# A change to a kernel

A Trainium2 kernel in raw Bass. Each change is traced through the code before it is run; then its result is given, and at the end why.

## The inputs

From the reference program:

~~~python
kernel_name = 'mk_conv_preact_d2_conv_nchw128_67c502'
_drawn_inputs = setup_inputs
def setup_inputs(seed: int = 0):
    np.random.seed(seed)
    _w = jnp.asarray
    def _rec_inputs():
        import jax
        import jax.numpy as jnp
        _gk = jax.random.key(seed)
        x = -0.000125 + 0.9999 * jax.random.normal(jax.random.fold_in(_gk, 1), (16, 128, 128, 128), jnp.float32)
        return x
    x = _rec_inputs()
    def _L0_conv_setup():
        import jax, jax.numpy as jnp
        import numpy as np
        key = jax.random.key(seed)
        k1, k2 = jax.random.split(key)
        x = jax.random.normal(k1, (16, 128, 128, 128), dtype=jnp.float32)
        weight = jax.random.normal(k2, (128, 128, 3, 3), dtype=jnp.float32)
        return {'x': x, 'weight': weight}
    _L0_conv_all = _L0_conv_setup()
    _L0_conv_in = {k: v for k, v in _L0_conv_all.items() if k in ('weight', )}
    del _L0_conv_all
    def _L1_conv_setup():
        import jax, jax.numpy as jnp
        import numpy as np
        key = jax.random.key(seed)
        k1, k2 = jax.random.split(key)
        z_e = jax.random.normal(k1, (32, 128, 64, 64), dtype=jnp.float32)
        embedding = jax.random.normal(k2, (512, 128), dtype=jnp.float32)
        return {'z_e': z_e, 'embedding': embedding}
    _L1_conv_all = _L1_conv_setup()
    _L1_conv_in = {k: v for k, v in _L1_conv_all.items() if k in ('embedding', )}
    del _L1_conv_all
    return {
        "x": x,
        "L0_conv_weight": _L0_conv_in["weight"],
        "L1_conv_embedding": _L1_conv_in["embedding"],
    }
def setup_inputs(seed=0):
    import zlib
    import numpy as np
    out = dict(_drawn_inputs(seed))
    spreads = {}
    factors = {}
    for name, (base, spread) in spreads.items():
        noise = np.random.default_rng([zlib.crc32(name.encode()), seed]).standard_normal(out[name].shape)
        drawn = base * np.exp(spread * noise) if base else spread * noise
        out[name] = jnp.asarray(drawn.astype(out[name].dtype))
    for name, factor in factors.items():
        out[name] = (out[name] * factor).astype(out[name].dtype)
    return out
~~~

## The kernel

This version passes the check below. Parts that the changes do not touch are left out, as marked.

~~~python
from contextlib import ExitStack
import numpy as np
import concourse.bass as bass
from concourse import mybir
F32 = mybir.dt.float32
F16 = mybir.dt.float16
I32 = mybir.dt.int32
U32 = mybir.dt.uint32
ALU = mybir.AluOpType
ACT = mybir.ActivationFunctionType
AX = mybir.AxisListType
P = 128
IMGS, H, W = 16, 128, 128
CODES = 512
BLOCKS = CODES // P
TAPS = 9
SEGS = 4
KW = 3
PROW = 2
COUPLES = 2 * PROW
ROWS = 4
CH = ROWS * W
TILES = CH // P
CPI = H // ROWS
PPI = CPI // 2
PAIRS = IMGS * PPI
HALO = 2
GROUP = 4
EPS = 1e-5
L_STAT = PPI + 1
L_LOAD = L_STAT + 1
L_VQZ = PPI + 1
L_VQ = L_VQZ + 1
L_OUT = L_VQ + 1
RING = L_LOAD + L_VQ + 2
ZS = 64.0
WS = 256.0
C_ID, C_GRP, C_CODE = 0, P, 2 * P
C_ALL = 2 * P + BLOCKS
def constants():
    c = np.zeros((P, C_ALL), np.float32)
    c[:, C_ID:C_ID + P] = np.eye(P)
    c[:, C_GRP:C_GRP + P] = np.kron(np.eye(P // GROUP), np.full((GROUP, GROUP), 1.0 / GROUP))
    c[:, C_CODE:C_CODE + BLOCKS] = np.arange(P)[:, None] + P * np.arange(BLOCKS)[None, :]
    return c
def walk(eng, pair, gn):
    def span(lo, hi, on):
        with eng.Fori(lo, hi) as t:
            pair(t, on)
    front = {"stats1"}
    conv = {"stats1", "convz", "conv", "end"}
    full = conv | {"vqz", "vq", "idx0", "idx1", "out0", "out1"}
    pair(-L_STAT, front)
    with eng.Fori(1, L_STAT - 1) as i:
        pair(i - L_STAT, front)
    gn(1, 0, -1)
    pair(-1, {"stats1", "convz"}, first=True)
    pair(0, conv - {"end"})
    pair(1, conv)
    span(2, 15, conv)
    gn(1, 1, 15)
    pair(15, conv, first=True)
    pair(16, conv)
    gn(2, 0, 17)
    pair(17, conv | {"vqz"})
    pair(18, conv | {"vqz", "vq", "idx1"})
    pair(19, full)
    span(20, 31, full)
    with eng.Fori(1, IMGS - 2) as j:
        gn(1, j + 1, PPI * j + 15)
        pair(PPI * j + 15, full, first=True)
        pair(PPI * j + 16, full)
        gn(2, j, PPI * j + 17)
        with eng.Fori(PPI * j + 17, PPI * j + 31) as t:
            pair(t, full)
    late = full - {"stats1"}
    j = IMGS - 2
    gn(1, j + 1, PPI * j + 15)
    pair(PPI * j + 15, late, first=True)
    pair(PPI * j + 16, late)
    gn(2, j, PPI * j + 17)
    span(PPI * j + 17, PPI * j + 31, late)
    pair(PAIRS - 1, late - {"convz"})
    tail = {"vqz", "vq", "idx0", "idx1", "out0", "out1"}
    pair(PAIRS, tail | {"end"})
    gn(2, IMGS - 1, PAIRS + 1)
    span(PAIRS + 1, PAIRS + L_VQZ, tail)
    pair(PAIRS + L_VQZ, tail - {"vqz"})
    pair(PAIRS + L_VQ, {"idx0", "out0", "out1"})
def program(nc, x, weight, embedding, const, out):
    ctx = ExitStack()
    with ctx:
        def sb(name, shape, dt=F32):
            return ctx.enter_context(nc.sbuf_tensor(name, shape, dt))
        def pb(name, shape, dt=F32):
            return ctx.enter_context(nc.psum_tensor(name, shape, dt))
        def sem(name):
            return ctx.enter_context(nc.semaphore(name))
# ... lines 99 to 106 left out
        t32 = [sb(f"t32{k}", [P, COUPLES, W + HALO]) for k in range(2)]
        th = sb("th", [P, 2, SEGS, COUPLES, W + HALO], F16)
        m1 = sb("m1", [P, COUPLES, W])
# ... lines 110 to 118 left out
        stat = [None, sb("stat1", [P, 2, PPI, 1]), sb("stat2", [P, 2, PPI, 1])]
        neg_shift = [None, sb("neg_shift1", [P, 1]), sb("neg_shift2", [P, 1])]
        next_shift = sb("next_shift", [P, 1])
        gn_ab = [None, sb("gn_ab1", [P, 2]), sb("gn_ab2", [P, 2])]
        gt = sb("gt", [P, 16])
        small = sb("small", [P, 16])
        conv_scale = small[:, 0:1]
        code_scale = small[:, 1:2]
# ... lines 127 to 146 left out
        ps_code = pb("ps_code", [P, CH])
        ps_gn = ps_idx
# ... lines 149 to 151 left out
        stat_done = [None, sem("stat1_done"), sem("stat2_done")]
        zb_done = sem("zb_done")
        t32_done = sem("t32_done")
        thi_done = sem("thi_done")
        th_done = sem("th_done")
        seg_done = sem("seg_done")
        m1_done = sem("m1_done")
        xm_done = sem("xm_done")
        x1_done = sem("x1_done")
        shift_done = sem("shift_done")
        z32v_done = sem("z32v_done")
# ... lines 163 to 169 left out
        row_done = sem("row_done")
        onehot_done = sem("onehot_done")
        code_done = sem("code_done")
        out_done = sem("out_done")
        gn_dve = sem("gn_dve")
        gn_pe = sem("gn_pe")
        gn_act = sem("gn_act")
        gn_ready = [None, sem("gn_ready1"), sem("gn_ready2")]
        in_const, in_w, in_e = sem("in_const"), sem("in_w"), sem("in_e")
        su_dve = sem("su_dve")
        su_pe = sem("su_pe")
        su_pool = sem("su_pool")
        GN_DVE = 16
        GN_MEANS, GN_DIST, GN_VAR = 5, 8, 9
        xv = x.rearrange("b c (k h r) w -> c b k h (r w)", h=2, r=ROWS)
        ov = out.rearrange("b c (k h r) w -> c b k h (r w)", h=2, r=ROWS)
        def pixels(pair):
            return ring[:, pair % RING, :, :, :].rearrange("p c e w -> p (c e w)")
        def slot(pair, h):
            return pixels(pair)[:, h * CH:(h + 1) * CH]
        def rows(pair, e):
            return ring[:, pair % RING, :, e, :]
        d = [zb[:, 2 * (i // 2):2 * (i // 2) + 2 * COUPLES, :].rearrange(
            "p (k e) w -> p k e w", e=2)[:, :, i % 2, :] for i in range(4)]
        seg_input = [(d[1], d[2], ALU.add), (d[2], d[1], ALU.subtract),
                     (d[0], d[2], ALU.subtract), (d[1], d[3], ALU.subtract)]
        def couples(ps):
            return ps[:, :].rearrange("p (k w) -> p k w", w=W)
        def gn_turn(k, m):
            if isinstance(m, int) and (k, m) in ((1, 0), (2, IMGS - 1)):
                return 0 if k == 1 else 2 * m + 1
            return 2 * m - 1 if k == 1 else 2 * m + 2
        def hold(eng, s, value):
            if not isinstance(value, int):
                value = eng.to_reg(value)
                eng.wait_ge(in_const, 16)
            eng.wait_ge(s, value)
        block = ctx.enter_context(nc.Block())
        @block.sync
        def _(sp):
            sp.dma_start(cst[:, :], const).then_inc(in_const, 16)
            sp.dma_start(w_nat.rearrange("p a b -> p (a b)"),
                         weight.rearrange("o c i j -> o (c i j)")).then_inc(in_w, 16)
            sp.dma_start(e_nat, embedding.rearrange("(b k) c -> k b c", k=P)).then_inc(in_e, 16)
            def load(p, h):
                if not (isinstance(p, int) and p == 0):
                    sp.wait_ge(loaded[h], 16 * p)
                sp.dma_start(slot(p, h), xv[:, p // PPI, p % PPI, h, :]).then_inc(loaded[h], 16)
            def store(p, h):
                values = 2 * p + h + 1, 16 * p
                if not isinstance(p, int):
                    values = [sp.to_reg(n) for n in values]
                sp.wait_ge(out_done, values[0])
                if not (isinstance(p, int) and p == 0):
                    sp.wait_ge(stored[h], values[1])
                sp.dma_start(ov[:, p // PPI, p % PPI, h, :], slot(p, h)).then_inc(stored[h], 16)
            for p in range(L_LOAD - L_STAT):
                for h in range(2):
                    load(p, h)
            def pair(t, on, first=False):
                for h in range(2):
                    if "stats1" in on and not (isinstance(t, int) and t + L_LOAD >= PAIRS):
                        if "reuse" in on:
                            sp.wait_ge(stored[h], 16 * (t + L_LOAD - RING + 1))
                        load(t + L_LOAD, h)
                    if f"out{h}" in on:
                        store(t - L_OUT, h)
            walk_loads(sp, pair, lambda: sp.wait_ge(su_dve, SU_DONE))
            for h in range(2):
                sp.wait_ge(stored[h], 16 * PAIRS)
        @block.scalar
        def _(act):
            def gn(k, m, t):
                turn = gn_turn(k, m)
                hold(act, gn_dve, GN_DVE * turn + GN_VAR)
                nc.scalar.activation(gt[:, 6:7], gt[:, 5:6], ACT.Sqrt).then_inc(gn_act, 1)
            def shift1(p):
                hold(act, loaded[0], 16 * (p + 1))
                nc.scalar.mul(neg_shift[1][:, :], pixels(p)[:, 0:1], -1.0).then_inc(shift_done, 1)
                hold(act, shift_done, p // PPI + 1)
            def stats(k, p, last):
                for k0, p0 in last:
                    hold(act, stat_done[k0], 2 * (p0 + 1))
                for n, func in enumerate((ACT.Identity, ACT.Square)):
                    nc.scalar.activation(junk[n][:, :], pixels(p), func, bias=neg_shift[k][:, :],
                                         accum_out=stat[k][:, n, p % PPI, :]
                                         ).then_inc(stat_done[k], 1)
            def row(t, h):
                if f"idx{h}" in row.on:
                    w = 2 * (t - L_VQ) + h - 1
                    hold(act, idx_spread, w + 1)
                    if not (isinstance(t, int) and w < 2):
                        hold(act, onehot_done, w - 1)
                    nc.scalar.copy(idx_row[1 - h][:, :], ps_idx[:, :]).then_inc(row_done, 1)
# ... lines 264 to 286 left out
            def hi(t, s):
                n = SEGS * (t + 1) + s
                hold(act, t32_done, n + 1)
                if not (isinstance(t, int) and t < 0):
                    hold(act, seg_done, n - SEGS + 1)
                nc.scalar.copy(th[:, 0, s, :, :], t32[s % 2][:, :, :]).then_inc(thi_done, 1)
            def z_vq(t, h):
                c = 2 * (t - L_VQZ) + h
                hold(act, gn_ready[2], (t - L_VQZ) // PPI + 1)
                if not (isinstance(t, int) and c < 2):
                    hold(act, zv_done, c - 1)
                nc.scalar.activation(z32v[h][:, :], slot(t - L_VQZ, h), ACT.Identity,
                                     bias=gn_ab[2][:, 1:2], scale=gn_ab[2][:, 0:1]
                                     ).then_inc(z32v_done, 1)
            def hi_vq(t, h):
                c = 2 * (t - L_VQZ) + h
                if not (isinstance(t, int) and c < 2):
                    hold(act, score_done, TILES * (c - 1))
                hold(act, z32v_done, c + 1)
                nc.scalar.copy(zv[h][:, 0, :], z32v[h][:, :]).then_inc(zhv_done, 1)
            def pair(t, on, first=False):
                row.on = on
                if "convz" in on:
                    z_halo(t, first)
                if "convz" in on:
                    z_rows(t, first)
                row(t, 0)
                if "conv" in on:
                    hold(act, seg_done, SEGS * t + 1)
                    if not (isinstance(t, int) and t < 1):
                        hold(act, xm_done, 2 * t)
                    nc.scalar.mul(m1[:, :, :], couples(ps_m[0]), conv_scale).then_inc(m1_done, 1)
                if "convz" in on:
                    hi(t, 0)
                if "end" in on:
                    hold(act, x1_done, 4 * t)
                    if "vqz" in on:
                        hold(act, gn_ready[2], (t - 1) // PPI)
                    stats(2, t - 1, [(1, t - 1 + L_STAT)] if "stats1" in on
                          else [(1, PAIRS - 1), (2, t - 2)])
                if "vqz" in on:
                    z_vq(t, 0)
                if "convz" in on:
                    hi(t, 1)
                if "vqz" in on:
                    hi_vq(t, 0)
                row(t, 1)
                if "convz" in on:
                    hi(t, 2)
                if "stats1" in on:
                    p = t + L_STAT
                    if first:
                        shift1(p)
                    for h in range(2):
                        hold(act, loaded[h], 16 * (p + 1))
                    stats(1, p, [(2, t - 1)] if "end" in on else
                          [] if isinstance(p, int) and p == 0 else [(1, p - 1)])
                if "vqz" in on:
                    z_vq(t, 1)
                    hi_vq(t, 1)
                if "convz" in on:
                    hi(t, 3)
            shift1(0)
            walk(act, pair, gn)
        @block.gpsimd
        def _(pool):
            pool.wait_ge(su_dve, SU_EMAX)
            nc.gpsimd.partition_all_reduce(small[:, 9:10], small[:, 8:9], P,
                                           bass.bass_isa.ReduceOp.max).then_inc(su_pool, 1)
            def transform(t, s):
                p = t + 1
                if s == 0:
                    hold(pool, zb_done, 3 * (p + 1))
                n = SEGS * p + s
                if not (isinstance(n, int) and n < 2):
                    hold(pool, th_done, n - 1)
                a, b, op = seg_input[s]
                nc.gpsimd.tensor_tensor(t32[s % 2][:, :, :], a, b, op).then_inc(t32_done, 1)
            def lo(t, s):
                hold(pool, thi_done, SEGS * (t + 1) + s + 1)
                nc.gpsimd.tensor_tensor(th[:, 1, s, :, :], t32[s % 2][:, :, :], th[:, 0, s, :, :],
                                        ALU.subtract).then_inc(th_done, 1)
            def lo_vq(t, h):
                hold(pool, zhv_done, 2 * (t - L_VQZ) + h + 1)
                nc.gpsimd.tensor_tensor(zv[h][:, 1, :], z32v[h][:, :], zv[h][:, 0, :],
                                        ALU.subtract).then_inc(zv_done, 1)
            def pair(t, on, first=False):
                if "convz" in on:
                    transform(t, 0)
                    transform(t, 1)
                    lo(t, 0)
                if "conv" in on:
                    hold(pool, m1_done, t + 1)
                    for e in range(2):
                        nc.gpsimd.tensor_tensor(rows(t, e), rows(t, e), m1[:, :, :],
                                                ALU.add).then_inc(xm_done, 1)
                if "convz" in on:
                    transform(t, 2)
                    lo(t, 1)
                if "vqz" in on:
                    lo_vq(t, 0)
                if "convz" in on:
                    transform(t, 3)
                    lo(t, 2)
                if "vqz" in on:
                    lo_vq(t, 1)
                if "convz" in on:
                    lo(t, 3)
            walk(pool, pair, lambda k, m, t: None)
        @block.tensor
        def _(pe):
            pe.wait_ge(su_dve, SU_SPLIT)
            n = 0
            for tap in range(SEGS * KW):
                for part, src in enumerate((w_hi, w_lo)):
                    if n >= 2:
                        pe.wait_ge(su_dve, SU_SPLIT + n - 1)
                    nc.tensor.transpose(ps_t16[n % 2], src[:, tap, :],
                                        id16[:, :]).then_inc(su_pe, 1)
# ... lines 406 to 415 left out
            mm.then_inc(su_pe, 1)
            pe.wait_ge(su_dve, SU_DONE)
            gn_read = []
            def gn(k, m, t):
                turn = gn_turn(k, m)
                grp = cst[:, C_GRP:C_GRP + P]
                pe.wait_ge(gn_dve, GN_DVE * turn + GN_MEANS)
                if not (isinstance(t, int) and t <= L_VQ):
                    pe.wait_ge(row_done, 2 * (t - L_VQ) - 1)
                nc.tensor.matmul(ps_gn[:, 0:2], grp, gt[:, 0:2], start=True, stop=True).then_inc(gn_pe, 1)
                pe.wait_ge(gn_dve, GN_DVE * turn + GN_DIST)
                nc.tensor.matmul(ps_gn[:, 2:3], grp, gt[:, 4:5], start=True, stop=True).then_inc(gn_pe, 1)
                gn_read[:] = [GN_DVE * turn + GN_VAR]
            products = [(j, wp, zp) for j in range(KW) for wp, zp in ((0, 0), (1, 0), (0, 1))]
            def segment(t, s, part):
                if part == 0:
                    pe.wait_ge(th_done, SEGS * t + s + 1)
                    if not (isinstance(t, int) and t < 1):
                        if s == 0:
                            pe.wait_ge(m1_done, t)
                        else:
                            pe.wait_ge(x1_done, 4 * (t - 1) + s + 1)
# ... lines 438 to 441 left out
                                          start=(n == 0), stop=(n == len(products) - 1))
                if part:
                    mm.then_inc(seg_done, 1)
            def pair(t, on, first=False):
                for h in range(2):
                    v = 2 * (t - L_VQ) + h
                    w = v - 1
                    for q in range(TILES):
                        if "vq" in on:
                            if q == 0:
                                pe.wait_ge(zv_done, v + 1)
                            if not (isinstance(t, int) and TILES * v + q < 2):
                                pe.wait_ge(best_done, TILES * v + q - 1)
                            tile = slice(q * P, (q + 1) * P)
                            ps = ps_score[q % 2][:, :]
                            nc.tensor.matmul(ps, zv[h][:, 0, tile], eT[:, 0, :], start=True, stop=False)
                            nc.tensor.matmul(ps, zv[h][:, 0, tile], eT[:, 1, :], start=False, stop=False)
                            nc.tensor.matmul(ps, zv[h][:, 1, tile], eT[:, 0, :],
                                             start=False, stop=True).then_inc(score_done, 1)
                        if "conv" in on:
                            segment(t, 2 * h + q // 2, q % 2)
                        if f"out{h}" in on and q == 0:
                            y = w - 1
                            pe.wait_ge(onehot_done, y + 1)
                            if not (isinstance(t, int) and y < 1):
                                pe.wait_ge(out_done, y)
                            for b in range(BLOCKS):
                                for part in range(2):
                                    mm = nc.tensor.matmul(
                                        ps_code[:, :], eR[:, part, b, :], onehot[:, b, :],
                                        start=(b == 0 and part == 0),
                                        stop=(b == BLOCKS - 1 and part == 1))
                            mm.then_inc(code_done, 1)
                        if f"idx{h}" in on and q == 1:
                            pe.wait_ge(idx_done, w + 1)
                            if gn_read:
                                pe.wait_ge(gn_dve, gn_read.pop())
                            if not (isinstance(t, int) and w < 1):
                                pe.wait_ge(row_done, w)
                            for r in range(TILES):
                                mm = nc.tensor.matmul(ps_idx[:, r * P:(r + 1) * P],
                                                      idx16[1 - h][:, r:r + 1].to_broadcast([P, P]),
                                                      id16[:, :], start=True, stop=True)
                            mm.then_inc(idx_spread, 1)
            walk(pe, pair, gn)
        @block.vector
        def _(dve):
            v = nc.vector
            steps = [0]
            def link(ins):
                steps[0] += 1
                ins.then_inc(su_dve, 1)
                dve.wait_ge(su_dve, steps[0])
            dve.wait_ge(in_w, 16)
# ... lines 496 to 552 left out
            v.tensor_scalar(code_bias[:, :], ps_score[0][:, :], small[:, 2:3], None,
                            ALU.mult).then_inc(su_dve, 1)
            dve.wait_ge(su_dve, SU_DONE)
            def gn(k, m, t):
                turn = gn_turn(k, m)
                at = [0]
                def link(ins):
                    at[0] += 1
                    ins.then_inc(gn_dve, 1)
                    hold(dve, gn_dve, GN_DVE * turn + at[0])
                hold(dve, stat_done[k], 2 * PPI * (m + 1))
                link(v.tensor_reduce(gt[:, 0:2], stat[k][:, :, :, 0], AX.X, ALU.add))
                link(v.tensor_scalar(gt[:, 0:2], gt[:, 0:2], 1.0 / (H * W), None, ALU.mult))
                link(v.tensor_tensor(gt[:, 2:3], gt[:, 0:1], gt[:, 0:1], ALU.mult))
                link(v.tensor_tensor(gt[:, 1:2], gt[:, 1:2], gt[:, 2:3], ALU.subtract))
                link(v.tensor_tensor(gt[:, 0:1], gt[:, 0:1], neg_shift[k][:, :], ALU.subtract))
                assert at[0] == GN_MEANS
                hold(dve, gn_pe, 2 * turn + 1)
                link(v.tensor_copy(gt[:, 8:10], ps_gn[:, 0:2]))
                link(v.tensor_tensor(gt[:, 3:4], gt[:, 0:1], gt[:, 8:9], ALU.subtract))
                link(v.tensor_tensor(gt[:, 4:5], gt[:, 3:4], gt[:, 3:4], ALU.mult))
                assert at[0] == GN_DIST
                hold(dve, gn_pe, 2 * turn + 2)
                link(v.scalar_tensor_tensor(gt[:, 5:6], ps_gn[:, 2:3], EPS, gt[:, 9:10],
                                            ALU.add, ALU.add))
                assert at[0] == GN_VAR
                hold(dve, gn_act, turn + 1)
                link(v.reciprocal(gt[:, 7:8], gt[:, 6:7]))
                link(v.tensor_tensor(gt[:, 10:11], gt[:, 7:8], gt[:, 7:8], ALU.mult))
                link(v.tensor_tensor(gt[:, 11:12], gt[:, 10:11], gt[:, 5:6], ALU.mult))
                link(v.tensor_scalar(gt[:, 12:13], gt[:, 11:12], -0.5, 1.5, ALU.mult, ALU.add))
                link(v.tensor_tensor(gt[:, 13:14], gt[:, 12:13], gt[:, 7:8], ALU.mult))
                if k == 2:
                    link(v.tensor_copy(neg_shift[2][:, :], next_shift[:, :]))
                else:
                    to = neg_shift[2] if isinstance(m, int) and m == 0 else next_shift
                    link(v.tensor_scalar(to[:, :], gt[:, 0:1], -1.0, None, ALU.mult))
                if not (isinstance(m, int) and m == 0):
                    if k == 1:
                        hold(dve, zb_done, 3 * PPI * m)
                    else:
                        hold(dve, z32v_done, CPI * m)
                link(v.tensor_scalar(gn_ab[k][:, 0:1], gt[:, 13:14], ZS, None, ALU.mult))
                assert at[0] == GN_DVE
                v.scalar_tensor_tensor(gn_ab[k][:, 1:2], gt[:, 8:9], -1.0, gn_ab[k][:, 0:1],
                                       ALU.mult, ALU.mult).then_inc(gn_ready[k], 1)
            def pair(t, on, first=False):
                for h in range(2):
                    c = 2 * (t - L_VQ) + h
                    w = c - 1
                    def top(q):
                        if "vq" not in on:
                            return
                        hold(dve, score_done, TILES * c + q + 1)
                        if not (isinstance(t, int) and TILES * c + q < 2):
                            hold(dve, place_done, TILES * c + q - 1)
                        v.tensor_tensor_reduce(scores[q % 2][:, :], ps_score[q % 2][:, :],
                                               code_bias[:, :], 1.0, -3.0e38, ALU.add, ALU.max,
                                               best[q % 2][:, 0:1]).then_inc(best_done, 1)
                    def find(c, q, h):
                        hold(dve, best_done, TILES * c + q + 1)
                        v.max_index(place[h][:, q, :], best[q % 2][:, :],
                                    scores[q % 2][:, :]).then_inc(place_done, 1)
                    def add(p, s, e, scale, step):
                        if step > 2:
                            hold(dve, x1_done, 4 * p + step - 2)
                        v.scalar_tensor_tensor(rows(p, e), couples(ps_m[s]), scale, rows(p, e),
                                               ALU.mult, ALU.add).then_inc(x1_done, 1)
                    top(0)
                    if f"idx{h}" in on:
                        find(w, TILES - 1, 1 - h)
                    if "end" in on and h == 0:
                        hold(dve, seg_done, SEGS * t)
                        add(t - 1, 3, 1, neg_conv_scale, 4)
                    if "conv" in on and h == 1:
                        hold(dve, seg_done, SEGS * t + 2)
                        hold(dve, xm_done, 2 * (t + 1))
                        add(t, 1, 0, conv_scale, 1)
# ... lines 631 to 636 left out
                    top(1)
                    if "vq" in on:
                        find(c, 0, h)
                    if f"out{h}" in on:
                        hold(dve, code_done, w)
                        y = slot(t - L_OUT, h)
                        v.scalar_tensor_tensor(y, ps_code[:, :], code_scale, y,
                                               ALU.mult, ALU.add).then_inc(out_done, 1)
                    top(2)
                    if "vq" in on:
                        find(c, 1, h)
                    if f"idx{h}" in on:
# ... lines 649 to 651 left out
                        for b in range(BLOCKS):
                            last = v.tensor_scalar(onehot[:, b, :], idx_row[1 - h][:, :],
                                                   cst[:, C_CODE + b:C_CODE + b + 1], None,
                                                   ALU.is_equal)
                        last.then_inc(onehot_done, 1)
                    top(3)
                    if "vq" in on:
                        find(c, 2, h)
                    if "conv" in on and h == 1:
                        hold(dve, seg_done, SEGS * t + 3)
                        add(t, 2, 0, conv_scale, 3)
            walk(dve, pair, gn)
SU_EMAX = 3
SU_SPLIT = 34
SU_DONE = SU_SPLIT + 2 * (SEGS * KW + BLOCKS) + 1
# ... lines 667 to 678 left out
def kernel(x, L0_conv_weight, L1_conv_embedding):
# ... lines 680 to 683 left out
    for name, a in (("x", x), ("weight", L0_conv_weight), ("embedding", L1_conv_embedding),
# ... lines 685 to 687 left out
        args.append(nc.dram_tensor(f"in_{name}", a.shape, mybir.dt.from_np(a.dtype),
                                   kind="ExternalInput").ap())
    args.append(nc.dram_tensor("out_0", x.shape, F32, kind="ExternalOutput").ap())
# ... lines 691 to 694 left out
~~~

## The check

Each version is built for the chip and then run in the instruction-level simulator with its race detector on. The run must end, and the outputs must be finite and agree with the reference within bounds. A version can fail by a data race, a semaphore race, a deadlock, NaN or inf, wrong values, a read of memory that it has not written, or a refusal by the build. The simulator fills memory that was never written with NaN and refuses most reads of bytes that still belong to an earlier tile.

## Change 1, to the kernel above

~~~diff
--- before.py
+++ after.py
@@ -43,50 +43,50 @@
     c[:, C_GRP:C_GRP + P] = np.kron(np.eye(P // GROUP), np.full((GROUP, GROUP), 1.0 / GROUP))
     c[:, C_CODE:C_CODE + BLOCKS] = np.arange(P)[:, None] + P * np.arange(BLOCKS)[None, :]
     return c
-def walk(eng, pair, gn):
+def walk(eng, pair):
     def span(lo, hi, on):
         with eng.Fori(lo, hi) as t:
             pair(t, on)
-    front = {"stats1"}
-    conv = {"stats1", "convz", "conv", "end"}
-    full = conv | {"vqz", "vq", "idx0", "idx1", "out0", "out1"}
+    front = {"stats1", "no_vq"}
+    convz = front | {"convz"}
+    conv = convz | {"conv", "end"}
+    full = conv - {"no_vq"} | {"vqz", "vq", "idx0", "idx1", "out0", "out1"}
     pair(-L_STAT, front)
-    with eng.Fori(1, L_STAT - 1) as i:
+    with eng.Fori(1, L_STAT - 2) as i:
         pair(i - L_STAT, front)
-    gn(1, 0, -1)
-    pair(-1, {"stats1", "convz"}, first=True)
+    pair(-2, front, gn=(1, 0))
+    pair(-1, convz, first=True)
     pair(0, conv - {"end"})
     pair(1, conv)
-    span(2, 15, conv)
-    gn(1, 1, 15)
-    pair(15, conv, first=True)
-    pair(16, conv)
-    gn(2, 0, 17)
-    pair(17, conv | {"vqz"})
-    pair(18, conv | {"vqz", "vq", "idx1"})
-    pair(19, full)
-    span(20, 31, full)
+    span(2, PPI - 2, conv)
+    pair(PPI - 2, conv, gn=(1, 1))
+    pair(PPI - 1, conv, first=True)
+    pair(PPI, conv)
+    pair(PPI + 1, conv | {"vqz"}, gn=(2, 0))
+    pair(PPI + 2, conv - {"no_vq"} | {"vqz", "vq", "idx1"})
+    pair(PPI + 3, full)
+    span(PPI + 4, 2 * PPI - 2, full)
     with eng.Fori(1, IMGS - 2) as j:
-        gn(1, j + 1, PPI * j + 15)
-        pair(PPI * j + 15, full, first=True)
-        pair(PPI * j + 16, full)
-        gn(2, j, PPI * j + 17)
-        with eng.Fori(PPI * j + 17, PPI * j + 31) as t:
+        pair(PPI * j + PPI - 2, full, gn=(1, j + 1))
+        pair(PPI * j + PPI - 1, full, first=True)
+        pair(PPI * j + PPI, full)
+        pair(PPI * j + PPI + 1, full, gn=(2, j))
+        with eng.Fori(PPI * j + PPI + 2, PPI * j + 2 * PPI - 2) as t:
             pair(t, full)
     late = full - {"stats1"}
-    j = IMGS - 2
-    gn(1, j + 1, PPI * j + 15)
-    pair(PPI * j + 15, late, first=True)
-    pair(PPI * j + 16, late)
-    gn(2, j, PPI * j + 17)
-    span(PPI * j + 17, PPI * j + 31, late)
+    last = PAIRS - PPI
+    pair(last - 2, full, gn=(1, IMGS - 1))
+    pair(last - 1, late, first=True)
+    pair(last, late)
+    pair(last + 1, late, gn=(2, IMGS - 2))
+    span(last + 2, PAIRS - 1, late)
     pair(PAIRS - 1, late - {"convz"})
-    tail = {"vqz", "vq", "idx0", "idx1", "out0", "out1"}
+    tail = {"no_conv", "vqz", "vq", "idx0", "idx1", "out0", "out1"}
     pair(PAIRS, tail | {"end"})
-    gn(2, IMGS - 1, PAIRS + 1)
-    span(PAIRS + 1, PAIRS + L_VQZ, tail)
+    pair(PAIRS + 1, tail, gn=(2, IMGS - 1))
+    span(PAIRS + 2, PAIRS + L_VQZ, tail)
     pair(PAIRS + L_VQZ, tail - {"vqz"})
-    pair(PAIRS + L_VQ, {"idx0", "out0", "out1"})
+    pair(PAIRS + L_VQ, {"no_conv", "idx0", "out0", "out1"})
 def program(nc, x, weight, embedding, const, out):
     ctx = ExitStack()
     with ctx:
@@ -170,6 +170,7 @@
         row_done = sem("row_done")
         onehot_done = sem("onehot_done")
         code_done = sem("code_done")
+        code_scaled = sem("code_scaled")
         out_done = sem("out_done")
         gn_dve = sem("gn_dve")
         gn_pe = sem("gn_pe")
@@ -179,8 +180,9 @@
         su_dve = sem("su_dve")
         su_pe = sem("su_pe")
         su_pool = sem("su_pool")
-        GN_DVE = 16
-        GN_MEANS, GN_DIST, GN_VAR = 5, 8, 9
+        GN_DVE = 13
+        GN_MEANS, GN_DIST, GN_VAR = 4, 7, 8
+        NO_CONV = 2 * (PAIRS - L_VQ) - 2
         xv = x.rearrange("b c (k h r) w -> c b k h (r w)", h=2, r=ROWS)
         ov = out.rearrange("b c (k h r) w -> c b k h (r w)", h=2, r=ROWS)
         def pixels(pair):
@@ -199,11 +201,20 @@
             if isinstance(m, int) and (k, m) in ((1, 0), (2, IMGS - 1)):
                 return 0 if k == 1 else 2 * m + 1
             return 2 * m - 1 if k == 1 else 2 * m + 2
+        def gn_half(gn):
+            return None if gn is None else 2 - gn[0]
         def hold(eng, s, value):
             if not isinstance(value, int):
                 value = eng.to_reg(value)
                 eng.wait_ge(in_const, 16)
             eng.wait_ge(s, value)
+        def lo(eng, t, s):
+            hold(eng, thi_done, SEGS * (t + 1) + s + 1)
+            eng.tensor_tensor(th[:, 1, s, :, :], t32[s % 2][:, :, :], th[:, 0, s, :, :],
+                              ALU.subtract).then_inc(th_done, 1)
+        def add_m1(eng, t, e):
+            hold(eng, m1_done, t + 1)
+            eng.tensor_tensor(rows(t, e), rows(t, e), m1[:, :, :], ALU.add).then_inc(xm_done, 1)
         block = ctx.enter_context(nc.Block())
         @block.sync
         def _(sp):
@@ -226,7 +237,7 @@
             for p in range(L_LOAD - L_STAT):
                 for h in range(2):
                     load(p, h)
-            def pair(t, on, first=False):
+            def pair(t, on, first=False, gn=None):
                 for h in range(2):
                     if "stats1" in on and not (isinstance(t, int) and t + L_LOAD >= PAIRS):
                         if "reuse" in on:
@@ -239,10 +250,9 @@
                 sp.wait_ge(stored[h], 16 * PAIRS)
         @block.scalar
         def _(act):
-            def gn(k, m, t):
-                turn = gn_turn(k, m)
-                hold(act, gn_dve, GN_DVE * turn + GN_VAR)
-                nc.scalar.activation(gt[:, 6:7], gt[:, 5:6], ACT.Sqrt).then_inc(gn_act, 1)
+            def gn_root(gn):
+                hold(act, gn_dve, GN_DVE * gn_turn(*gn) + GN_VAR)
+                nc.scalar.activation(gt[:, 11:12], gt[:, 10:11], ACT.Sqrt).then_inc(gn_act, 1)
             def shift1(p):
                 hold(act, loaded[0], 16 * (p + 1))
                 nc.scalar.mul(neg_shift[1][:, :], pixels(p)[:, 0:1], -1.0).then_inc(shift_done, 1)
@@ -304,12 +314,20 @@
                     hold(act, score_done, TILES * (c - 1))
                 hold(act, z32v_done, c + 1)
                 nc.scalar.copy(zv[h][:, 0, :], z32v[h][:, :]).then_inc(zhv_done, 1)
-            def pair(t, on, first=False):
+            def scale_codes(t, h):
+                y = 2 * (t - L_VQ) + h - 2
+                hold(act, code_done, y + 1)
+                hold(act, xm_done, 2 * PAIRS)
+                hold(act, out_done, y)
+                nc.scalar.mul(m1[:, :, :], couples(ps_code), code_scale).then_inc(code_scaled, 1)
+            def pair(t, on, first=False, gn=None):
                 row.on = on
                 if "convz" in on:
                     z_halo(t, first)
                 if "convz" in on:
                     z_rows(t, first)
+                if "no_conv" in on and "out0" in on:
+                    scale_codes(t, 0)
                 row(t, 0)
                 if "conv" in on:
                     hold(act, seg_done, SEGS * t + 1)
@@ -318,36 +336,46 @@
                     nc.scalar.mul(m1[:, :, :], couples(ps_m[0]), conv_scale).then_inc(m1_done, 1)
                 if "convz" in on:
                     hi(t, 0)
-                if "end" in on:
-                    hold(act, x1_done, 4 * t)
-                    if "vqz" in on:
-                        hold(act, gn_ready[2], (t - 1) // PPI)
-                    stats(2, t - 1, [(1, t - 1 + L_STAT)] if "stats1" in on
-                          else [(1, PAIRS - 1), (2, t - 2)])
-                if "vqz" in on:
-                    z_vq(t, 0)
-                if "convz" in on:
-                    hi(t, 1)
-                if "vqz" in on:
-                    hi_vq(t, 0)
-                row(t, 1)
-                if "convz" in on:
-                    hi(t, 2)
                 if "stats1" in on:
                     p = t + L_STAT
                     if first:
                         shift1(p)
                     for h in range(2):
                         hold(act, loaded[h], 16 * (p + 1))
-                    stats(1, p, [(2, t - 1)] if "end" in on else
-                          [] if isinstance(p, int) and p == 0 else [(1, p - 1)])
+                    if "end" in on and not (isinstance(t, int) and t < 2):
+                        before = [(2, t - 2)]
+                    else:
+                        before = [] if isinstance(p, int) and p == 0 else [(1, p - 1)]
+                    stats(1, p, before)
+                if "convz" in on:
+                    hi(t, 1)
+                if "vqz" in on and gn is None:
+                    z_vq(t, 0)
+                    hi_vq(t, 0)
+                if "no_conv" in on and "out1" in on:
+                    scale_codes(t, 1)
+                row(t, 1)
+                if "convz" in on:
+                    hi(t, 2)
+                if gn is not None and gn[0] == 2:
+                    gn_root(gn)
+                if "vqz" in on and gn is not None:
+                    z_vq(t, 0)
+                    hi_vq(t, 0)
+                if "end" in on:
+                    hold(act, x1_done, 4 * t)
+                    if "vqz" in on:
+                        hold(act, gn_ready[2], (t - 1) // PPI)
+                    stats(2, t - 1, [(1, t + L_STAT)] if "stats1" in on else [(2, t - 2)])
                 if "vqz" in on:
                     z_vq(t, 1)
                     hi_vq(t, 1)
                 if "convz" in on:
                     hi(t, 3)
+                if gn is not None and gn[0] == 1:
+                    gn_root(gn)
             shift1(0)
-            walk(act, pair, gn)
+            walk(act, pair)
         @block.gpsimd
         def _(pool):
             pool.wait_ge(su_dve, SU_EMAX)
@@ -362,37 +390,51 @@
                     hold(pool, th_done, n - 1)
                 a, b, op = seg_input[s]
                 nc.gpsimd.tensor_tensor(t32[s % 2][:, :, :], a, b, op).then_inc(t32_done, 1)
-            def lo(t, s):
-                hold(pool, thi_done, SEGS * (t + 1) + s + 1)
-                nc.gpsimd.tensor_tensor(th[:, 1, s, :, :], t32[s % 2][:, :, :], th[:, 0, s, :, :],
-                                        ALU.subtract).then_inc(th_done, 1)
             def lo_vq(t, h):
                 hold(pool, zhv_done, 2 * (t - L_VQZ) + h + 1)
                 nc.gpsimd.tensor_tensor(zv[h][:, 1, :], z32v[h][:, :], zv[h][:, 0, :],
                                         ALU.subtract).then_inc(zv_done, 1)
-            def pair(t, on, first=False):
+            def add_codes(t, h):
+                y = 2 * (t - L_VQ) + h - 2
+                hold(pool, code_scaled, y - NO_CONV + 1)
+                nc.gpsimd.tensor_tensor(slot(t - L_OUT, h), slot(t - L_OUT, h), m1[:, :, :].rearrange(
+                    "p k w -> p (k w)"), ALU.add).then_inc(out_done, 1)
+            def pair(t, on, first=False, gn=None):
+                if "no_vq" in on:
+                    if "convz" in on:
+                        for s in range(SEGS):
+                            transform(t, s)
+                    if "vqz" in on:
+                        for h in range(2):
+                            lo_vq(t, h)
+                    return
+                if "no_conv" in on:
+                    for h in range(2):
+                        if f"out{h}" in on:
+                            add_codes(t, h)
+                        if "vqz" in on:
+                            lo_vq(t, h)
+                    return
                 if "convz" in on:
                     transform(t, 0)
                     transform(t, 1)
-                    lo(t, 0)
+                    lo(pool, t, 0)
                 if "conv" in on:
-                    hold(pool, m1_done, t + 1)
                     for e in range(2):
-                        nc.gpsimd.tensor_tensor(rows(t, e), rows(t, e), m1[:, :, :],
-                                                ALU.add).then_inc(xm_done, 1)
+                        add_m1(pool, t, e)
                 if "convz" in on:
                     transform(t, 2)
-                    lo(t, 1)
+                    lo(pool, t, 1)
                 if "vqz" in on:
                     lo_vq(t, 0)
                 if "convz" in on:
                     transform(t, 3)
-                    lo(t, 2)
+                    lo(pool, t, 2)
                 if "vqz" in on:
                     lo_vq(t, 1)
                 if "convz" in on:
-                    lo(t, 3)
-            walk(pool, pair, lambda k, m, t: None)
+                    lo(pool, t, 3)
+            walk(pool, pair)
         @block.tensor
         def _(pe):
             pe.wait_ge(su_dve, SU_SPLIT)
@@ -416,16 +458,20 @@
             mm.then_inc(su_pe, 1)
             pe.wait_ge(su_dve, SU_DONE)
             gn_read = []
-            def gn(k, m, t):
-                turn = gn_turn(k, m)
+            def gn_sums(gn, step, spread):
+                turn = gn_turn(*gn)
                 grp = cst[:, C_GRP:C_GRP + P]
-                pe.wait_ge(gn_dve, GN_DVE * turn + GN_MEANS)
-                if not (isinstance(t, int) and t <= L_VQ):
-                    pe.wait_ge(row_done, 2 * (t - L_VQ) - 1)
-                nc.tensor.matmul(ps_gn[:, 0:2], grp, gt[:, 0:2], start=True, stop=True).then_inc(gn_pe, 1)
-                pe.wait_ge(gn_dve, GN_DVE * turn + GN_DIST)
-                nc.tensor.matmul(ps_gn[:, 2:3], grp, gt[:, 4:5], start=True, stop=True).then_inc(gn_pe, 1)
-                gn_read[:] = [GN_DVE * turn + GN_VAR]
+                if step == 0:
+                    pe.wait_ge(gn_dve, GN_DVE * turn + GN_MEANS)
+                    if spread is not None:
+                        pe.wait_ge(row_done, spread)
+                    nc.tensor.matmul(ps_gn[:, 0:2], grp, gt[:, 2:4],
+                                     start=True, stop=True).then_inc(gn_pe, 1)
+                else:
+                    pe.wait_ge(gn_dve, GN_DVE * turn + GN_DIST)
+                    nc.tensor.matmul(ps_gn[:, 2:3], grp, gt[:, 7:8],
+                                     start=True, stop=True).then_inc(gn_pe, 1)
+                    gn_read[:] = [GN_DVE * turn + GN_VAR]
             products = [(j, wp, zp) for j in range(KW) for wp, zp in ((0, 0), (1, 0), (0, 1))]
             def segment(t, s, part):
                 if part == 0:
@@ -442,7 +488,7 @@
                                           start=(n == 0), stop=(n == len(products) - 1))
                 if part:
                     mm.then_inc(seg_done, 1)
-            def pair(t, on, first=False):
+            def pair(t, on, first=False, gn=None):
                 for h in range(2):
                     v = 2 * (t - L_VQ) + h
                     w = v - 1
@@ -483,7 +529,9 @@
                                                       idx16[1 - h][:, r:r + 1].to_broadcast([P, P]),
                                                       id16[:, :], start=True, stop=True)
                             mm.then_inc(idx_spread, 1)
-            walk(pe, pair, gn)
+                        if h == gn_half(gn) and q >= 2:
+                            gn_sums(gn, q - 2, w + 1 if f"idx{h}" in on else None)
+            walk(pe, pair)
         @block.vector
         def _(dve):
             v = nc.vector
@@ -553,50 +601,59 @@
             v.tensor_scalar(code_bias[:, :], ps_score[0][:, :], small[:, 2:3], None,
                             ALU.mult).then_inc(su_dve, 1)
             dve.wait_ge(su_dve, SU_DONE)
-            def gn(k, m, t):
+            def gn_part(gn, part):
+                k, m = gn
                 turn = gn_turn(k, m)
-                at = [0]
-                def link(ins):
-                    at[0] += 1
-                    ins.then_inc(gn_dve, 1)
-                    hold(dve, gn_dve, GN_DVE * turn + at[0])
-                hold(dve, stat_done[k], 2 * PPI * (m + 1))
-                link(v.tensor_reduce(gt[:, 0:2], stat[k][:, :, :, 0], AX.X, ALU.add))
-                link(v.tensor_scalar(gt[:, 0:2], gt[:, 0:2], 1.0 / (H * W), None, ALU.mult))
-                link(v.tensor_tensor(gt[:, 2:3], gt[:, 0:1], gt[:, 0:1], ALU.mult))
-                link(v.tensor_tensor(gt[:, 1:2], gt[:, 1:2], gt[:, 2:3], ALU.subtract))
-                link(v.tensor_tensor(gt[:, 0:1], gt[:, 0:1], neg_shift[k][:, :], ALU.subtract))
-                assert at[0] == GN_MEANS
-                hold(dve, gn_pe, 2 * turn + 1)
-                link(v.tensor_copy(gt[:, 8:10], ps_gn[:, 0:2]))
-                link(v.tensor_tensor(gt[:, 3:4], gt[:, 0:1], gt[:, 8:9], ALU.subtract))
-                link(v.tensor_tensor(gt[:, 4:5], gt[:, 3:4], gt[:, 3:4], ALU.mult))
-                assert at[0] == GN_DIST
-                hold(dve, gn_pe, 2 * turn + 2)
-                link(v.scalar_tensor_tensor(gt[:, 5:6], ps_gn[:, 2:3], EPS, gt[:, 9:10],
-                                            ALU.add, ALU.add))
-                assert at[0] == GN_VAR
-                hold(dve, gn_act, turn + 1)
-                link(v.reciprocal(gt[:, 7:8], gt[:, 6:7]))
-                link(v.tensor_tensor(gt[:, 10:11], gt[:, 7:8], gt[:, 7:8], ALU.mult))
-                link(v.tensor_tensor(gt[:, 11:12], gt[:, 10:11], gt[:, 5:6], ALU.mult))
-                link(v.tensor_scalar(gt[:, 12:13], gt[:, 11:12], -0.5, 1.5, ALU.mult, ALU.add))
-                link(v.tensor_tensor(gt[:, 13:14], gt[:, 12:13], gt[:, 7:8], ALU.mult))
-                if k == 2:
-                    link(v.tensor_copy(neg_shift[2][:, :], next_shift[:, :]))
+                def col(n):
+                    return gt[:, n:n + 1]
+                def after(step):
+                    hold(dve, gn_dve, GN_DVE * turn + step)
+                if part == "means":
+                    hold(dve, stat_done[k], 2 * PPI * (m + 1))
+                    v.tensor_reduce(gt[:, 0:2], stat[k][:, :, :, 0], AX.X, ALU.add).then_inc(gn_dve, 1)
+                    after(1)
+                    v.tensor_scalar(gt[:, 4:6], gt[:, 0:2], 1.0 / (H * W), None,
+                                    ALU.mult).then_inc(gn_dve, 1)
+                    after(2)
+                    v.tensor_tensor(col(2), col(4), neg_shift[k][:, :], ALU.subtract).then_inc(gn_dve, 1)
+                    v.scalar_tensor_tensor(col(3), col(4), col(4), col(5), ALU.mult,
+                                           ALU.subtract).then_inc(gn_dve, 1)
+                elif part == "distance":
+                    hold(dve, gn_pe, 2 * turn + 1)
+                    v.tensor_copy(gt[:, 8:10], ps_gn[:, 0:2]).then_inc(gn_dve, 1)
+                    v.tensor_tensor(col(6), col(2), ps_gn[:, 0:1], ALU.subtract).then_inc(gn_dve, 1)
+                    after(6)
+                    v.tensor_tensor(col(7), col(6), col(6), ALU.mult).then_inc(gn_dve, 1)
+                elif part == "variance":
+                    hold(dve, gn_pe, 2 * turn + 2)
+                    after(7)
+                    v.scalar_tensor_tensor(col(10), ps_gn[:, 2:3], EPS, col(9),
+                                           ALU.add, ALU.subtract).then_inc(gn_dve, 1)
                 else:
-                    to = neg_shift[2] if isinstance(m, int) and m == 0 else next_shift
-                    link(v.tensor_scalar(to[:, :], gt[:, 0:1], -1.0, None, ALU.mult))
-                if not (isinstance(m, int) and m == 0):
-                    if k == 1:
-                        hold(dve, zb_done, 3 * PPI * m)
+                    hold(dve, gn_act, turn + 1)
+                    v.reciprocal(col(12), col(11)).then_inc(gn_dve, 1)
+                    after(9)
+                    v.scalar_tensor_tensor(col(13), col(12), col(10), col(12), ALU.mult,
+                                           ALU.mult).then_inc(gn_dve, 1)
+                    after(10)
+                    v.tensor_scalar(col(14), col(13), -0.5, 1.5, ALU.mult, ALU.add).then_inc(gn_dve, 1)
+                    if k == 2:
+                        v.tensor_copy(neg_shift[2][:, :], next_shift[:, :]).then_inc(gn_dve, 1)
                     else:
-                        hold(dve, z32v_done, CPI * m)
-                link(v.tensor_scalar(gn_ab[k][:, 0:1], gt[:, 13:14], ZS, None, ALU.mult))
-                assert at[0] == GN_DVE
-                v.scalar_tensor_tensor(gn_ab[k][:, 1:2], gt[:, 8:9], -1.0, gn_ab[k][:, 0:1],
-                                       ALU.mult, ALU.mult).then_inc(gn_ready[k], 1)
-            def pair(t, on, first=False):
+                        to = neg_shift[2] if isinstance(m, int) and m == 0 else next_shift
+                        v.tensor_scalar(to[:, :], col(2), -1.0, None, ALU.mult).then_inc(gn_dve, 1)
+                    if not (isinstance(m, int) and m == 0):
+                        if k == 1:
+                            hold(dve, zb_done, 3 * PPI * m)
+                        else:
+                            hold(dve, z32v_done, CPI * m)
+                    after(12)
+                    v.scalar_tensor_tensor(gn_ab[k][:, 0:1], col(14), ZS, col(12), ALU.mult,
+                                           ALU.mult).then_inc(gn_dve, 1)
+                    after(GN_DVE)
+                    v.scalar_tensor_tensor(gn_ab[k][:, 1:2], col(8), -1.0, gn_ab[k][:, 0:1],
+                                           ALU.mult, ALU.mult).then_inc(gn_ready[k], 1)
+            def pair(t, on, first=False, gn=None):
                 for h in range(2):
                     c = 2 * (t - L_VQ) + h
                     w = c - 1
@@ -624,6 +681,18 @@
                     if "end" in on and h == 0:
                         hold(dve, seg_done, SEGS * t)
                         add(t - 1, 3, 1, neg_conv_scale, 4)
+                    if "no_vq" in on and h == 0:
+                        if "convz" in on:
+                            lo(dve, t, 0)
+                        if "conv" in on:
+                            for e in range(2):
+                                add_m1(dve, t, e)
+                        if "convz" in on:
+                            lo(dve, t, 1)
+                    if h == gn_half(gn):
+                        gn_part(gn, "means")
+                    if gn is not None and gn[0] == 2 and h == 1:
+                        gn_part(gn, "variance")
                     if "conv" in on and h == 1:
                         hold(dve, seg_done, SEGS * t + 2)
                         hold(dve, xm_done, 2 * (t + 1))
@@ -637,7 +706,9 @@
                     top(1)
                     if "vq" in on:
                         find(c, 0, h)
-                    if f"out{h}" in on:
+                    if gn is not None and gn[0] == 2 and h == 1:
+                        gn_part(gn, "scalars")
+                    if f"out{h}" in on and "no_conv" not in on:
                         hold(dve, code_done, w)
                         y = slot(t - L_OUT, h)
                         v.scalar_tensor_tensor(y, ps_code[:, :], code_scale, y,
@@ -654,13 +725,21 @@
                                                    cst[:, C_CODE + b:C_CODE + b + 1], None,
                                                    ALU.is_equal)
                         last.then_inc(onehot_done, 1)
+                    if h == gn_half(gn):
+                        gn_part(gn, "distance")
                     top(3)
                     if "vq" in on:
                         find(c, 2, h)
                     if "conv" in on and h == 1:
                         hold(dve, seg_done, SEGS * t + 3)
                         add(t, 2, 0, conv_scale, 3)
-            walk(dve, pair, gn)
+                    if "no_vq" in on and "convz" in on and h == 1:
+                        lo(dve, t, 2)
+                        lo(dve, t, 3)
+                if gn is not None and gn[0] == 1:
+                    gn_part(gn, "variance")
+                    gn_part(gn, "scalars")
+            walk(dve, pair)
 SU_EMAX = 3
 SU_SPLIT = 34
 SU_DONE = SU_SPLIT + 2 * (SEGS * KW + BLOCKS) + 1
~~~

### Trace

1. The hunks, in the diff's order.
- `walk`: gn turns become `gn=` arguments of a pair; flags `no_vq` and `no_conv` are added, and (1,m) moves one pair earlier.
- New semaphore `code_scaled`; `GN_DVE` 16→13, marks 4/7/8; `NO_CONV`.
- `gn_half`; shared `lo` (th, `th_done`) and `add_m1` (rows, m1, `xm_done`).
- SP: signature only.
- ACT: `gn_root` on gt cols 10/11; `scale_codes` (ps_code→m1); stats 1 before stats 2; z_vq moved in gn pairs.
- Pool: `no_vq` keeps the transforms and `lo_vq`; `no_conv` runs `add_codes`.
- PE: `gn_sums` at q=2 and 3 of one half, in ps_gn (= ps_idx).
- DVE: `gn_part` in four pieces; `lo` and `add_m1` under `no_vq`; no output add under `no_conv`.

2. Trip coverage. PPI=16, PAIRS=256, L_STAT=17, L_VQZ=17, L_VQ=18, L_OUT=19. Gn pairs: (1,0) at -2, (1,1) at 14, (2,0) at 17; for j=1..13, (1,j+1) at 16j+14 and (2,j) at 16j+17; then (1,15) at 238, (2,14) at 241, (2,15) at 257. The first span of `full` ends at 29 and j=1 starts at 30; j=13's inner loop ends at 237 and 238 follows. Turns run 0,1,2,3,…,29,30,31. No pair is lost.

3. Does the gn count match? Means increments 1–4, distance 5–7, variance 8, scalars 9–13, so 4/7/8/13 hold. Arithmetic: col3 = mean²−E2 = −var; col10 = dist+EPS−col9 adds the variance back; col13 = r·v·r, col14 = 1.5−0.5·col13, scale = col14·ZS·r. The same Newton step results.

4. Same-engine reads inside gn. `after(2)` precedes cols 2 and 3; col 6 reads col 2 after `gn_pe`, which PE raised after waiting for 4; `after(6)` covers copy and subtract before PE may write ps_gn at 7; `after(9)`, `after(10)` and `after(12)` cover cols 12, 13 and 14. The last bias op waits for 13. Each DVE op has one PSUM input at most. All are ordered by waits, not by program order.

5. Could PE write ps_gn while ACT reads ps_idx, or overwrite it under DVE? Step 0 waits `row_done` w+1, the row of that half's spread at q=1. The next spread pops `GN_VAR` (8), after DVE's last read. With (2,j) the pop is at h=1, with (1,m) in the next pair at h=0, within one j body. Before pair 18 there are no spreads, so None leaves no row to wait for. Closed.

6. Statistics buffers. (1,j+1) at t=16j+14 needs stats 1 through p=t+17=16j+31, done in this same ACT pair; DVE's means sits at h=1 and waits 32(m+1). At t+1 `shift1` overwrites neg_shift[1]; ACT's `gn_root` has waited for VAR, after the means read. (2,j) at 16j+17 needs pair 16j+15, whose stats ran at 16j+16. ACT's stats 2 of 16j+16 waits gn_ready[2]≥j+1, so neg_shift[2] and stat2 are safe.

7. Junk chain. At t=1 stats 1 waits (1,17), the previous one since pair 0 has no end; from t=2 it waits (2,t−2), the previous pair's last. Stats 2 waits (1,t+17). At 239 without stats 1 it waits (2,237), the last of pair 238. Consistent.

8. Deadlock at a gn=2 pair, t=33? DVE h=0: top(0), find, means (ACT's previous pair only), then top(1), top(2), distance. PE's q=2 score needs only top(0); step 0 needs MEANS and ACT row(t,0); q=3 needs top(1); step 1 needs DIST, before top(3). DVE variance at h=1 needs step 1, already issued. Scalars wait for `gn_root`, which ACT reaches after row(t,1) and hi(t,2). The spread behind row(t,1) needs `GN_VAR`, issued before, and idx_done, whose writer is left out. hi(t,2) needs transform 2, which Pool issues before lo_vq(0), and seg_done 4t+3 from PE h=1 q=1. No cycle among printed lines.

9. A gn=1 pair, t=30. DVE means at h=1 waits for ACT stats 1, which follows z_halo, z_rows, row(t,0), m1 and hi(t,0) only. PE's h=1 step 0 waits row(t,1); ACT reaches it after hi(t,1), needing seg_done 4t+2 from h=0. hi(t,3) needs seg_done 4t+4, which PE raises at q=3 ahead of step 1. `gn_root` comes last, DVE's variance also. At t=14 DVE has first lo 0, add_m1, lo 1, whose hi(t,1) does not wait for means. No cycle.

10. Does sharing `th_done` and `xm_done` make a semaphore race? DVE's last lo is (17,3), count 76. Pool's transform(18,1) has n=77 and waits 76 before Pool's first lo, so Pool increments start only after all of DVE's. For xm_done, ACT's m1 at 18 waits 36 before m1_done 19, which Pool awaits. Both handovers are ordered.

11. `add_m1` on DVE lost Pool's `zb_done` wait. The preceding `lo(dve, t, 0)` waits thi_done, whose ACT copy waited t32_done, whose Pool transform waited zb_done. Every `no_vq` pair with conv has convz, so the chain holds. t32 reuse: transform s+2 waits for th_done of lo s, whichever engine ran it.

12. Pair 17: Pool runs four transforms, then lo_vq. T2 and T3 need DVE lo 0 and lo 1, both in h=0. ACT's `gn_root` precedes z_vq; lo 3 on DVE waits for hi(17,3), after scalars. The order is consistent.

13. Tail. At t=256, h=0: y=2·238−2=474=`NO_CONV`, so code_scaled≥1. ACT waits code_done 475, xm_done 512 and out_done 474, so DVE's last out_done precedes and m1 is free; later values of out_done free it again after each Pool add. PE's next ps_code write waits out_done, after ACT's read. Last y at 274, h=1 is 511, making 512. m1 and slot are both 512 flat elements in the same order.

14. Does the tail lock at 257? Pool: add_codes(0), lo_vq(0), add_codes(1). ACT: scale 0, row 0, scale 1, row 1, gn_root, z_vq(0). Of Pool's steps scale 1 needs only add_codes(0); lo_vq(0) then gets zhv_done. Of Pool's steps PE code h=1 needs add_codes(0) only. It proceeds.

15. Left out: `walk_loads`, `z_halo`, `z_rows`, idx_done's writer and part of segment. The printed call to walk_loads keeps its form, and SP's pair takes the extra argument with a default. The idx_done writer's place before top(1) cannot be seen.

16. Weighing. No race, count error or cycle was found. The riskiest new access is Pool's first lo after DVE's, closed by `hold(pool, th_done, n - 1)` at 76; next is ACT's read of ps_code, closed by `hold(act, code_done, y + 1)`. The forecast is a pass, with residual risk in the unseen lines.

Verdict before the run: it passes the check (chance of passing: 85 in 100).

### Result

The version deadlocked.

~~~text
DeadlockException: Deadlock detected!
simulate(): machine quiescent with 33 timeline(s) still parked — deadlock:
  core 0 I-147: parked on SemWait { wait: SyncWait { sync_type: semaphore, id: 127, ant_name: Some("out_done"), wait_mode: sem_ge_imm, wait_value: Some(1), wait_reg: None }, receive_overhead_ns: 0 }
  core 0 I-2671: parked on SemWait { wait: SyncWait { sync_type: semaphore, id: 109, ant_name: Some("th_done"), wait_mode: sem_ge_imm, wait_value: Some(74), wait_reg: None }, receive_overhead_ns: 35 }
  core 0 I-3870: parked on SemWait { wait: SyncWait { sync_type: semaphore, id: 128, ant_name: Some("gn_dve"), wait_mode: sem_ge_imm, wait_value: Some(30), wait_reg: None }, receive_overhead_ns: 29 }
[cut]
~~~

## Trying a fix

The printed message, which is cut, has one timeline waiting for gn_dve 30 = 13·2+4: PE in gn_sums step 0 of turn 2, gn (2,0), pair 17. Another waits for th_done 74 = n−1 with n=75: Pool's transform(17,3), which needs DVE's lo(17,1). That lo needs thi_done 74 from ACT's hi(17,1), whose hold is seg_done 73−4+1=70. PE raises 70 only in segment(17,1,1), at h=0 q=3, but it is parked at q=2 on the means, and change 1 put `gn_part(gn, "means")` behind lo 1 on DVE. Steps 8 and 12 missed this cycle. out_done 1 is SP's first store, a consequence. The means must precede `lo(dve, t, 1)`; the fix puts them ahead of DVE's whole `no_vq` block. They need only pair 16's statistics. Moving them keeps PE's order; no other `no_vq` pair has its gn half at 0.

~~~diff
--- before.py
+++ after.py
@@ -682,4 +682,6 @@
                         hold(dve, seg_done, SEGS * t)
                         add(t - 1, 3, 1, neg_conv_scale, 4)
+                    if h == gn_half(gn):
+                        gn_part(gn, "means")
                     if "no_vq" in on and h == 0:
                         if "convz" in on:
@@ -690,6 +692,4 @@
                         if "convz" in on:
                             lo(dve, t, 1)
-                    if h == gn_half(gn):
-                        gn_part(gn, "means")
                     if gn is not None and gn[0] == 2 and h == 1:
                         gn_part(gn, "variance")
~~~

DVE now raises gn_dve 30 before lo 0, so PE passes step 0 and raises seg_done 70 at q=3 before waiting for the distance. ACT's hi(17,1), DVE's lo 1 and transform(17,3) then follow, and the distance comes after lo 1. Counts stay the same, and pairs without `no_vq` or with the means at h=1 keep their order. The remaining risk is a race or deadlock in later pairs that this stop hid, or in left-out lines. Chance of passing: 86 in 100.

The patched version passed the check.

The run confirms that the patched order ends, without a race and with right values; the patched version was not run on a chip. The patch cures the fault and keeps the whole change. It gives up having DVE's `lo` 0 and `add_m1` of pair 17 ahead of the means. Placing the means between `add_m1` and `lo(dve, t, 1)` would break the same cycle by the code; that was not run.

## Why change 1 failed

A wait on an in-order stream holds back every later increment of that stream, so engines must not form a ring in which each waits ahead of what the next one needs; here the ring is PE, DVE and ACT. This rests on the code's waits. Before change 1 the turn ran between pairs and every `lo` was Pool's, so no `lo` stood before the means on DVE. The Trainium skill's page on hangs names unsatisfiable semaphore waits as a cause, so a chip would hang too (not run).

The trace in hindsight. Step 12 visited the right pair. Its sentence "T2 and T3 need DVE lo 0 and lo 1, both in h=0." is true, but its conclusion "The order is consistent." is false. It followed Pool and ACT but left out PE, and assumed that DVE reaches lo 1 freely.

Step 8 had traced the k=2 cycle only at t=33, where `full` drops `no_vq` and DVE has no `lo` in front of means. Its finding did not carry over to t=17. Step 9 had the missing number, "hi(t,1), needing seg_done 4t+2 from h=0", but applied it to a k=1 turn, whose means stands in h=1.

Step 16's "No race, count error or cycle was found" therefore missed this cycle, and its forecast of a pass was wrong. The patched version passed with one block moved, so the deciding counts in steps 3 and 10 hold.

To carry over. When a change inserts waits into pairs selected by flags, trace the cycle on every engine for each combination of flags that occurs, including the one-off pair where two of them meet; a steady-state trip does not stand for it.
